# A change to a kernel

A Trainium2 kernel in raw Bass. Each change is traced through the code before it is run; then its result is given, and at the end why.

## The inputs

The reference program's inputs, by name, type and shape:

~~~text
x: float32 [128, 64, 128]
ctx_1024: float32 [128, 64, 128]
mask_BxS2_bf0: bool [128, 64]
L0_xattn_Wq: float32 [128, 1024]
L0_xattn_Wk: float32 [128, 1024]
L0_xattn_Wv: float32 [128, 1024]
L0_xattn_Wo: float32 [1024, 128]
L0_xattn_bo: float32 [128]
L0_ffn_ln_g: float32 [128]
L0_ffn_ln_b: float32 [128]
L0_ffn_rW: float32 [128, 8]
L0_ffn_rb: float32 [8]
L0_ffn_W1: float32 [8, 128, 256]
L0_ffn_b1: float32 [8, 256]
L0_ffn_W2: float32 [8, 256, 128]
L0_ffn_b2: float32 [8, 128]
~~~

## The kernel

This version passes the check below. Parts that the changes do not touch are left out, as marked.

~~~python
from contextlib import ExitStack
import concourse.bass as bass
from concourse import mybir
F32 = mybir.dt.float32
F32R = mybir.dt.float32r
BF16 = mybir.dt.bfloat16
U8 = mybir.dt.uint8
I32 = mybir.dt.int32
ALU = mybir.AluOpType
ACT = mybir.ActivationFunctionType
AX_X = mybir.AxisListType.X
P = 128
LN_EPS = 1e-5
NEG = -3.3895313892515355e38
TILE = 256
PAD_TOKEN = 20000.0
RING = 5
# ... lines 18 to 25 left out
ORDER_START = ["P2"] + [f"K{i}{a}" for i in (2, 3) for a in range(4)]
# ... lines 27 to 30 left out
def unit_owner(name):
    if name[0] == "K":
        return (0, 1) if name[2] == "0" else (1, 0)
    if name[0] == "V":
        return (2, 0)
    if name[0] == "P":
        return (2, 1)
    return {"T": (1, 0), "RZ": (1, 0), "RL": (0, 1), "RX": (0, 1)}[name if name[0] == "R" else "T"]
def total(order, who=None):
    return len(order) if who is None else sum(unit_owner(name)[who] for name in order)
class Group:
    def __init__(self, order, previous, base):
        self.order, self.previous, self.base = order, previous, base
# ... lines 44 to 47 left out
    def done(self, name, who=None):
        return self.count(who, self.order.index(name) + 1)
# ... lines 50 to 53 left out
        before = self.order[n] if n >= 0 else self.previous[n]
# ... lines 55 to 58 left out
    def bank(self, name):
        return (self.phase + self.order.index(name)) % RING
def xattn_ffn_kernel(nc, x, ctx_in, mask, Wq, Wk, Wv, Wo, bo, ln_g, ln_b, rW, rb, W1, b1, W2, b2, out):
    B, S, D = x.shape
    INNER = Wq.shape[1]
    DH = 64
    H = INNER // DH
    E, _, HF = W1.shape
    FC = HF // P
    NP = B * S // P
    GP = 4
    NG = NP // GP
    TG = GP * P
    NTOK = B * S
# ... lines 73 to 83 stand in the diff
            return es.enter_context(nc.sbuf_tensor(name, shape, dt))
        def sem(name):
            return es.enter_context(nc.semaphore(name))
        xs = sb("xs", [P, NP, D])
        c_in = sb("c_in", [P, GP, D])
        z = sb("z", [P, GP, D])
        SUB = 2 * P
        zT = [sb(f"zT{i}", [P, SUB]) for i in range(2)]
# ... lines 92 to 95 left out
        Nh = sb("Nh", [P, 2, H // 2, D], F32R)
        Nl = sb("Nl", [P, 2, H // 2, D], F32R)
        kf = sb("kf", [P, H, TG])
        kfs = [kf[:, 8 * i:8 * i + 8, :].rearrange("p h t -> p (h t)").rearrange("p (h t) -> p h t", t=2 * P)
               for i in range(2)]
        vf = [sb(f"vf{i}", [P, 2, H // 2, D]) for i in range(2)]
        pr = [sb(f"pr{i}", [P, H, S]) for i in range(2)]
        pT = sb("pT", [P, H // 2, P])
        mask_b = sb("mask_b", [P, NP, S], BF16)
        B1, B2 = FC * D, FC * D + FC
        experts = sb("experts", [P, E, 2 * HF + B2 + D])
        upper_b = sb("upper_b", [P, P], BF16)
        ones_b = sb("ones_b", [P, P], BF16)
        b2_parts = sb("b2_parts", [3, E, D], BF16)
# ... lines 110 to 118 stand in the diff
        vec_rows = sb("vec_rows", [E * FC + 2, P])
        vec_cols = sb("vec_cols", [P, E * FC + 2])
        b1c = vec_cols[:, 0:E * FC]
        gc = vec_cols[:, E * FC:E * FC + 1]
        bc = vec_cols[:, E * FC + 1:E * FC + 2]
        bc_wide = sb("bc_wide", [P, P])
        b1_sum = sb("b1_sum", [P, E * FC])
        rW_g = sb("rW_g", [P, E])
        rb_sum = sb("rb_sum", [P, E])
        rank = sb("rank", [P, E])
        region = sb("region", [P, E])
        half = sb("half", [P, 2 * GP])
# ... lines 131 to 144 left out
        wgt = sb("wgt", [P, 2, NP])
# ... lines 146 to 149 left out
        wq_s = kf[:, 0:2, :]
        wk_s = kf[:, 2:4, :]
        wv_s = kf[:, 4:6, :]
# ... lines 153 to 160 stand in the diff
        cursor = [0]
        def part(*shape):
# ... lines 163 to 165 left out
            cols = flat[:, cursor[0]:cursor[0] + n]
# ... lines 167 to 194 left out
        tile_e_i = sb("tile_e_i", [P, NT], I32)
        next_i = sb("next_i", [P, E], I32)
        ix_i = [sb(f"ix_i{i}", [P, TJ], I32) for i in range(DEEP)]
        pad_ix = sb("pad_ix", [P, DEEP, TJ])
        k_tile = sb("k_tile", [P, NB_MAX])
        slots = nc.dram_tensor("slots", [REGION * E + TILE, D + 2], F32, kind="Internal").ap()
        mixed = nc.dram_tensor("mixed", [2 * B * S + DEEP * TILE, D], F32, kind="Internal").ap()
        bank = [es.enter_context(nc.psum_tensor(f"bank{i}", [P, 512], F32)) for i in range(8)]
        ring = bank[0:RING]
        s_ps = bank[5:7]
        o_ps = bank[7]
# ... lines 206 to 215 stand in the diff
        sc_ps = sem("sc_ps")
        sm_st = sem("sm_st")
# ... lines 218 to 237 left out
        fold_ps, fold_ok = sem("fold_ps"), sem("fold_ok")
# ... lines 239 to 245 left out
        b2_ok = sem("b2_ok")
# ... lines 247 to 251 left out
        stored = sem("stored")
        block = es.enter_context(nc.Block())
# ... lines 254 to 259 stand in the diff
        start = Group(ORDER_START, None, lambda who: 0)
        tail = Group(ORDER_TAIL, ORDER_LAST,
                     lambda who: after_first(who) + total(ORDER, who) * (NG - 2) + total(ORDER_LAST, who))
        def group_of(g, first=False, last=False):
            if first:
                return Group(ORDER_FIRST, ORDER_START, lambda who: total(ORDER_START, who))
            return Group(ORDER_LAST if last else ORDER, ORDER,
                         lambda who: after_first(who) + total(ORDER, who) * (g - 1))
        @block.sync
# ... lines 269 to 279 stand in the diff
            sp.wait_ge(consts, CONSTS)
            sp.dma_start(slots[E * REGION:E * REGION + TILE, :].rearrange("(j p) c -> p j c", p=P),
                         pad_rows[:, :, :]).then_inc(pad_ok, 16)
            sp.wait_ge(st_ok, 9)
            sp.dma_start(xs[:, GP:2 * GP, :], x_t[:, GP:2 * GP, :]).then_inc(ld_x, 16)
            def load_next(gr, g, last=False):
                sp.wait_ge(unit, gr.done("P0"))
                sp.dma_start(c_in[:, :, :], c_t[:, bass.ds(g * GP + GP, GP), :]).then_inc(ld_c, 16)
                if not last:
                    sp.wait_ge(st_ok, 9 * g + 18)
                    sp.dma_start(xs[:, bass.ds(g * GP + 2 * GP, GP), :],
                                 x_t[:, bass.ds(g * GP + 2 * GP, GP), :]).then_inc(ld_x, 16)
# ... lines 292 to 324 left out
            with aligned_loop(mybir.EngineType.SP, 0, NG // 4 - 1) as gg:
                for buf in range(4):
                    g = 4 * gg + buf
                    sp.wait_ge(fin, FIN * g + FIN)
                    sp.dma_start(out_t[:, bass.ds(g * GP, GP), :], xs[:, bass.ds(g * GP, GP), :]).then_inc(stored, 16)
                    load_y(g + 4, buf)
            for g in range(NG - 4, NG):
                sp.wait_ge(fin, FIN * g + FIN)
                sp.dma_start(out_t[:, g * GP:g * GP + GP, :], xs[:, g * GP:g * GP + GP, :]).then_inc(stored, 16)
            sp.wait_ge(stored, 16 * NG)
# ... lines 335 to 343 stand in the diff
            pool.memset(group_step[:, :], float(2 * TG)).then_inc(consts, 1)
            pool.memset(pad_rows[:, :, :], 0.0).then_inc(consts, 1)
            for e in range(E):
                pool.memset(rank[:, e:e + 1], float(E - e)).then_inc(consts, 1)
                pool.memset(region[:, e:e + 1], float(REGION * e)).then_inc(consts, 1)
            pool.iota(zrow[:, :, D], pattern=[[1, GP]], base=0, channel_multiplier=2 * GP,
                      allow_small_or_imprecise_dtypes=True).then_inc(consts, 1)
            pool.iota(pad_ix[:, :, :], pattern=[[TILE, DEEP], [P, TILE // P]], base=2 * NTOK, channel_multiplier=1,
# ... lines 352 to 372 stand in the diff
                pool.tensor_tensor(idle_p[:, q:q + 1], half[:, 0:1], half[:, 0:1], ALU.mult).then_inc(idle_ok, 1)
            def deviations(m, n, dev):
                wide = m["rs"].shape[1]
                pool.tensor_tensor(m["rs"][:, :], m["ve"][:, :], half[:, 0:wide], ALU.pow).then_inc(dev, 1)
            def centre(m, src, dst, mid):
                pool.tensor_tensor(dst, src, m["mv"][:, :, 0].unsqueeze(2).to_broadcast([P, GP, D]),
                                   ALU.subtract).then_inc(mid, 1)
            def scaled(rs, src, dst, done):
                pool.tensor_tensor(dst, src, rs.unsqueeze(2).to_broadcast([P, GP, D]), ALU.mult).then_inc(done, GP)
            def prep(g, transposed=None, between=None, ahead=None):
                if transposed is not None:
                    pool.wait_ge(unit, transposed)
                rows = xs[:, bass.ds(g * GP, GP), :]
# ... lines 386 to 418 left out
            def send_rows(rows, ix, first, end):
                for q in range(first, end):
                    k, t = q // GP, q % GP
                    pool.indirect_dma_start(
                        out=slots, out_offset=bass.IndirectOffsetOnAxis(ap=ix[:, k, t:t + 1], axis=0),
                        in_=rows[:, t, :], in_offset=None).then_inc(sent, 16)
            def send_at(r, gr, name, q):
                pool.wait_ge(unit, gr.done(name))
                before_scatter(r, q)
                send_rows(zrow, slot_ix, q, q + 1)
            def send(r, rows=zrow, ix=slot_ix, upto=2 * GP):
                pool.wait_ge(zn_ok, GP * r + GP)
                if not (isinstance(r, int) and r == 0):
                    pool.wait_ge(tok_ok, r)
# ... lines 433 to 441 stand in the diff
            x1_base(0)
            send(0, upto=1)
            send_at(0, group_of(1), "V33", 1)
            send_at(0, group_of(2), "P0", 2)
            prep(3, group_of(2).done("P0"), between=lambda: send_at(0, group_of(2), "V00", 3),
# ... lines 447 to 484 left out
            pool.wait_ge(att_ps, 2 * NP)
# ... lines 486 to 488 left out
            for s in range(NT):
# ... lines 490 to 492 left out
                for j in range(TJ):
                    pool.indirect_dma_start(
                        out=mixed, out_offset=bass.IndirectOffsetOnAxis(ap=ix_i[buf][:, j:j + 1], axis=0),
                        in_=y_sb[buf][:, j, :], in_offset=None).then_inc(out_s[buf], 16)
# ... lines 497 to 509 stand in the diff
                act.activation(zT[par][:, :], ps[:, 0:SUB], ACT.Copy).then_inc(act_ev, 1)
                act.activation(cTh[par][:, :], ps[:, SUB:2 * SUB], ACT.Copy).then_inc(act_ev, 1)
            def key_unit(gr, name):
                act.wait_ge(unit, gr.done(name))
                u = 4 * (int(name[1]) % 2) + int(name[2])
# ... lines 515 to 534 stand in the diff
            def r_exp(r):
                act.wait_ge(lg_ok, r + 1)
                act.activation(rt[:, 1], rt[:, 0], ACT.Exp).then_inc(ex_ok, 1)
            def t_unit(gr, name, n, t):
# ... lines 539 to 546 stand in the diff
                if k == 0 and not (isinstance(n, int) and n < 2):
                    act.wait_ge(att_ps, 2 * n - 2)
                par_h, q4 = k // 2, k % 2
                for b in range(2):
                    act.activation(vf[par][64 * par_h:64 * par_h + 64, b, 4 * q4:4 * q4 + 4, :],
                                   ring[gr.bank(name)][64 * b:64 * b + 64, :].rearrange("p (j n) -> p j n", n=D),
                                   ACT.Copy).then_inc(act_ev, 1)
# ... lines 554 to 556 left out
                               ACT.Exp).then_inc(exped, 1)
            def group(g, first=False, last=False):
# ... lines 559 to 569 stand in the diff
                        t_unit(gr, f"T{i}0", n - 1, 0)
                    value_unit(gr, f"V{i}0", n, par)
# ... lines 572 to 581 left out
                    if keyed:
                        key_unit(gr, f"K{i}1")
                    value_unit(gr, f"V{i}2", n, par)
                    if keyed:
                        key_unit(gr, f"K{i}2")
                    if keyed and i % 2 == 1:
                        key_unit(gr, f"K{i}3")
                    value_unit(gr, f"V{i}3", n, par)
# ... lines 590 to 598 stand in the diff
                group(g)
            group(NG - 1, last=True)
            for t in range(2):
                t_unit(tail, f"T0{t}", NP - 1, t)
            r_unit(tail)
            r_exp(NG - 1)
            def hi_part(s, deep):
# ... lines 606 to 608 left out
                act.activation(z_hi[deep], bank[deep % 2][:, 0:TILE], ACT.Copy).then_inc(ch_hi, 1)
# ... lines 610 to 637 left out
            def scale_second(g, buf):
                act.wait_ge(yl[buf], 4 * (g - buf) + 16)
                for t in range(GP):
                    act.activation(y_in[buf][:, 1, t, :], y_in[buf][:, 1, t, :], ACT.Copy,
                                   scale=wgt[:, 1, bass.ds(g * GP + t, 1)]).then_inc(ysc, 1)
# ... lines 643 to 647 left out
        def _(pe):
            def split_product(ps, lh, ll, rh, rl):
# ... lines 650 to 684 stand in the diff
                    pe.wait_ge(dve_ev if before[0] else act_ev, before[1])
            def input_unit(gr, name, g, half):
                ring_free(gr, name)
                ps = ring[gr.bank(name)]
                pe.wait_ge(z_ok, GP * g + GP)
                for t in range(2):
                    pe.transpose(ps[:, t * P:(t + 1) * P], z[:, 2 * half + t, :], ident[:, :])
                pe.wait_ge(ld_c, 16 * g + 16)
# ... lines 693 to 734 left out
            def attend(n, par):
                if not (isinstance(n, int) and n == 0):
                    pe.wait_ge(att_ok, n)
                for t in range(2):
                    for j in range(4 * t, 4 * t + 4):
                        for b in range(2):
                            last = pe.matmul(o_ps[64 * b:64 * b + 64, 0:D], pT[:, j, 64 * b:64 * b + 64],
                                             vf[par][:, b, j, :], start=(j == 0), stop=(j == H // 2 - 1),
                                             skip_group_check=True)
                    last.then_inc(att_ps, 1)
            def scores(n, i):
                par, at = i // 2, P * (i % 2)
                heads = [s_ps[hf][:, :].rearrange("p (h s) -> p h s", s=S) for hf in range(2)]
                mrow = mask_b[:, n, :].unsqueeze(1).to_broadcast([P, 8, S])
# ... lines 749 to 762 stand in the diff
                toks = slice(P * (i % 2), P * (i % 2) + P)
                heads = (slice(None), k // 2, slice(4 * (k % 2), 4 * (k % 2) + 4), slice(None))
                split_product(ring[gr.bank(name)][:, :].rearrange("p (j n) -> p j n", n=D),
                              cTh[par][:, toks], cTl[par][:, toks], Nh[heads], Nl[heads]).then_inc(unit, 1)
            def key_unit(gr, name):
                ring_free(gr, name)
                u, par = 4 * (int(name[1]) % 2) + int(name[2]), 1 - int(name[1]) // 2
                for a in range(2):
                    last = split_product(ring[gr.bank(name)][:, SUB * a:SUB * (a + 1)], Ah[:, 2 * u + a, :],
                                         Al[:, 2 * u + a, :], cTh[par][:, :], cTl[par][:, :])
                last.then_inc(unit, 1)
            def group(g, first=False, last=False):
                gr, r = group_of(g, first, last), g - 1
                kept = start if first else group_of(0, True) if isinstance(g, int) and g == 1 else group_of(g - 1)
                for i in range(GP):
                    n, par = GP * g + i, i % 2
                    if f"P{i}" in gr.order:
                        input_unit(gr, f"P{i}", g + i // 2, 1 - i // 2)
                    if first and i == 0:
# ... lines 782 to 787 stand in the diff
                    keyed = not (last and i >= 2)
                    if not (first and i == 0):
                        t_half(gr, f"T{i}0", n - 1, 1 - par, 0)
                    value_unit(gr, f"V{i}0", i)
                    if keyed:
                        if i % 2 == 0:
                            pe.wait_ge(dve_ev, gr.done(f"P{i}", 1))
                        key_unit(gr, f"K{i}0")
# ... lines 796 to 805 left out
                    if keyed:
                        key_unit(gr, f"K{i}2")
                    if not (first and i == 0):
                        pe.wait_ge(act_ev, gr.done(f"T{i}1", 0))
# ... lines 810 to 812 left out
                    if keyed and i % 2 == 1:
                        key_unit(gr, f"K{i}3")
# ... lines 815 to 827 stand in the diff
                group(g)
            group(NG - 1, last=True)
            for t in range(2):
                t_half(tail, f"T0{t}", NP - 1, 1, t)
            pe.wait_ge(act_ev, tail.done("T01", 0))
            attend(NP - 1, 1)
# ... lines 834 to 886 left out
        def _(dve):
            def norm_stats(src, m, done, g):
                for t in range(GP):
                    dve.bn_stats(m["st"][:, t, :], src(t)).then_inc(done, 1)
                dve.wait_ge(done, 9 * g + 4)
                dve.memset(idle[:, :], 0.0)
                for t in range(GP):
                    dve.bn_aggr(m["mv"][:, t, :], m["st"][:, t, :]).then_inc(done, 1)
                dve.wait_ge(done, 9 * g + 8)
                dve.tensor_scalar(m["ve"][:, 0:GP], m["mv"][:, :, 1], LN_EPS, None, ALU.add).then_inc(done, 1)
            def twice_normed(r):
                dve.tensor_scalar(norm[1]["ve"][:, GP:2 * GP], norm[1]["mv"][:, :, 1], 1.0 + LN_EPS, LN_EPS * LN_EPS,
                                  ALU.mult, ALU.add).then_inc(s2_ok, 1)
# ... lines 900 to 962 stand in the diff
                                  ALU.subtract).then_inc(dve_ev, 1)
            def key_unit(gr, name):
                dve.wait_ge(unit, gr.done(name))
                u, par = 4 * (int(name[1]) % 2) + int(name[2]), 1 - int(name[1]) // 2
                dve.tensor_copy(kfs[par][:, 2 * u:2 * u + 2, :],
                                ring[gr.bank(name)].rearrange("p (h t) -> p h t", h=2)).then_inc(dve_ev, 1)
            def add_attention(n):
                dve.wait_ge(att_ps, 2 * n + 2)
                dve.tensor_tensor(xs[:, n, :], o_ps[:, 0:D], xs[:, n, :], ALU.add).then_inc(att_ok, 1)
            def shift_half(n, par, t):
                hs = slice(8 * t, 8 * t + 8)
                src = s_ps[t][:, :].rearrange("p (h s) -> p h s", s=S)
                dve.wait_ge(sc_ps, 2 * n + t + 1)
# ... lines 976 to 1060 left out
            def group(g, first=False, last=False):
                gr, r = group_of(g, first, last), g - 1
                second = isinstance(g, int) and g == 1
                kept = group_of(0, True) if second else group_of(g - 1)
                for i in range(GP):
                    n, par = GP * g + i, i % 2
                    if not (first and i < 2):
                        if i == 2:
                            dve.wait_ge(bo_ok, g + 1)
# ... lines 1070 to 1075 stand in the diff
                        twice_normed(r)
                    if i == 2 and not first and not second:
# ... lines 1078 to 1080 left out
                    if i == 3 and not first:
                        route_a(gr, r, first=second)
                    if not (first and i < 2):
                        dve.wait_ge(unit, (gr if i else kept).done(f"T{i - 1 if i else 3}1"))
                    shift_half(n, par, 0)
                    shift_half(n, par, 1)
                    if f"K{i}0" in gr.order:
                        key_unit(gr, f"K{i}0")
                    if i == 3 and not first:
# ... lines 1090 to 1108 stand in the diff
                group(g)
            group(NG - 1, last=True)
            add_attention(NP - 2)
            add_attention(NP - 1)
            dve.wait_ge(att_ok, NP)
            norm_stats(lambda t: xs[:, (NG - 1) * GP + t, :], norm[1], s1_ok, NG - 1)
            twice_normed(NG - 1)
            dve.wait_ge(r1_ok, NG)
            for t in range(GP):
                dve.tensor_scalar(zlast[:, t, 0:D], xs[:, (NG - 1) * GP + t, :], norm[1]["mv"][:, t, 0:1],
                                  norm[1]["rs"][:, GP + t:GP + t + 1], ALU.subtract, ALU.mult).then_inc(zn_ok, 1)
# ... lines 1120 to 1150 left out
            step(dve.tensor_scalar(tile_code, tile_e, -1.0, float(E), ALU.mult, ALU.add))
# ... lines 1152 to 1154 left out
            route_b(NG - 1)
            dve.wait_ge(fold_ps, 2)
# ... lines 1157 to 1163 stand in the diff
                src = experts[:, bass.ds(e, 1), :].rearrange("p a c -> p (a c)")
                if not isinstance(s, int) or s >= DEEP:
                    dve.wait_ge(dn_ps, s - DEEP + 1)
                dve.tensor_copy(w_r[deep], src[:, 0:2 * HF]).then_inc(wc_ok, 1)
                dve.tensor_copy(w_f[deep], src[:, 2 * HF:2 * HF + B2]).then_inc(wc_ok, 1)
                dve.tensor_copy(w_b[deep][:, :], b2_parts[:, bass.ds(e, 1), :].rearrange("p a d -> p (a d)")).then_inc(
                    wc_ok, 1)
            def lo_part(s, deep):
# ... lines 1172 to 1174 left out
                dve.tensor_tensor(z_lo[deep], bank[deep % 2][:, 0:TILE], z_hi[deep].bitcast(F32),
                                  ALU.subtract).then_inc(cl_lo, 1)
# ... lines 1177 to 1183 left out
            def places(s, deep):
# ... lines 1185 to 1202 left out
            def add_experts(g, buf):
# ... lines 1204 to 1211 left out
                base = xs[:, bass.ds(g * GP, GP), :]
# ... lines 1213 to 1238 left out
~~~

## The check

Each version is built for the chip and then run in the instruction-level simulator with its race detector on. The run must end, and the outputs must be finite and agree with the reference within bounds. A version can fail by a data race, a semaphore race, a deadlock, NaN or inf, wrong values, a read of memory that it has not written, or a refusal by the build. The simulator fills memory that was never written with NaN and refuses most reads of bytes that still belong to an earlier tile. The race detector takes semaphore waits and drains, with what follows from them, as order. Queue order serves between TensorE's matmuls and transposes, except in the row-tile case below; on another engine it does not order a compute instruction's write after an earlier compute instruction's read, whatever the distance. It also counts as data races, when nothing orders them, two engines on one PSUM bank and 32-partition quadrant, reads included; two matmuls from different row tiles of one tiling mode into one bank and quadrant; and two Pool instructions in which different Q7 cores both read or both write the same 16 partitions, the cores being counted from each operand's start partition. A wait on an engine's compute instruction covers its earlier compute instructions. Most reads of SBUF or PSUM bytes last written under another tensor's name are refused, padding included.

## Change 1, to the kernel above

~~~diff
--- before.py
+++ after.py
@@ -73,11 +73,12 @@
     REGION = NTOK + TILE
     NB_MAX = NTOK // TILE
     NT = 2 * NTOK // TILE + E
+    HS = S // 2
     assert S == 64 and D == P and H == 16 and E == 8 and FC == 2 and NG == 16 and NT % 8 == 0
     x_t = x.rearrange("(n two) s d -> (two s) n d", two=2)
     c_t = ctx_in.rearrange("(n two) s d -> (two s) n d", two=2)
     out_t = out.rearrange("(n two) s d -> (two s) n d", two=2)
-    CONSTS = 9 + 2 * E + 3 + 7
+    CONSTS = 8 + 2 * E + 3 + 4
     TAB_NEXT, TAB_ALL = 1, 19
     with ExitStack() as es:
         def sb(name, shape, dt=F32):
@@ -110,9 +111,9 @@
         not_first = sb("not_first", [3, 2])
         ident = sb("ident", [P, P])
         ident_b = sb("ident_b", [P, P], BF16)
+        turned_b = sb("turned_b", [P, P], BF16)
         causal = sb("causal", [P, P])
         causal_q = sb("causal_q", [P, S])
-        sel2 = sb("sel2", [2, P], BF16)
         bo_b = sb("bo_b", [P, D])
         rb_b = sb("rb_b", [P, E])
         rW_s = sb("rW_s", [P, E])
@@ -153,8 +154,8 @@
         wo_s = kf[:, 6:8, :].rearrange("p a (j n) -> p (a j) n", n=D)
         wT = kf[:, 8:14, :].rearrange("p (w a) (j n) -> p w (a j) n", w=3, n=P)
         mask_raw = es.enter_context(nc.sbuf_tensor("mask_raw", [2, NP, S], U8))
-        mask_row = vf[0][0:2, :, :, :].rearrange("p a j n -> p (a j n)").bitcast(BF16).rearrange(
-            "p (n s) -> p n s", s=S)
+        mask_all = sb("mask_all", [P, NP, S], U8)
+        warm_b = sb("warm_b", [P, 512], BF16)
         w1_raw = vf[1][:, :, :, :].rearrange("p a j n -> p (a j n)").rearrange("p (e f) -> p e f", f=HF)
         zlast = pr[0][:, :, :].rearrange("p h s -> p (h s)")[:, 0:GP * (D + 2)].rearrange("p (t c) -> p t c", t=GP)
         flat = kf[:, :, :].rearrange("p h t -> p (h t)")
@@ -206,10 +207,11 @@
         ld_w = [sem(f"ld_w{i}") for i in range(4)]
         ld_c = sem("ld_c")
         ld_m, ld_v, ld_e, ld_x, ld_b = (sem(n) for n in ("ld_m", "ld_v", "ld_e", "ld_x", "ld_b"))
-        consts, pro_t, pro_tc, pro_m, pro_h, pro_l = (
-            sem(n) for n in ("consts", "pro_t", "pro_tc", "pro_m", "pro_h", "pro_l"))
-        mrow_ok, mk_ps, mk_ok, cq_ok, vec_ps, vec_ok, w1_ok = (
-            sem(n) for n in ("mrow_ok", "mk_ps", "mk_ok", "cq_ok", "vec_ps", "vec_ok", "w1_ok"))
+        consts, id_ok, pro_t, pro_ta, pro_td, pro_m, pro_h, pro_l = (
+            sem(n) for n in ("consts", "id_ok", "pro_t", "pro_ta", "pro_td", "pro_m", "pro_h", "pro_l"))
+        e1_ok = sem("e1_ok")
+        warm_ok, mk_ok, cq_ok, vec_ps, vec_ok, w1_ok = (
+            sem(n) for n in ("warm_ok", "mk_ok", "cq_ok", "vec_ps", "vec_ok", "w1_ok"))
         unit = sem("unit")
         act_ev = sem("act_ev")
         dve_ev = sem("dve_ev")
@@ -254,6 +256,10 @@
         def aligned_loop(engine, first, end):
             return nc.Fori(first, end, engines=[engine], head_slot={engine: 0})
         ROUTE = 23
+        T_BANK = (0, 1, 2, 3, 5, 6)
+        F_BANK = (4, 5, 6, 7, 7, 5, 6, 7)
+        def quarter(k):
+            return slice(4 * (k // 2 % 2), 4 * (k // 2 % 2) + 4)
         FIN = GP + 1
         def after_first(who):
             return total(ORDER_START, who) + total(ORDER_FIRST, who)
@@ -269,11 +275,11 @@
         def _(sp):
             sp.dma_start(wq_s, Wq.rearrange("d (a n) -> d a n", a=2)).then_inc(ld_w[0], 16)
             sp.dma_start(wk_s, Wk.rearrange("d (a n) -> d a n", a=2)).then_inc(ld_w[1], 16)
+            sp.dma_start(xs[:, 0:GP, :], x_t[:, 0:GP, :]).then_inc(ld_x, 16)
+            sp.dma_start(c_in[:, :, :], c_t[:, 0:GP, :]).then_inc(ld_c, 16)
             sp.dma_start(wv_s, Wv.rearrange("d (a n) -> d a n", a=2)).then_inc(ld_w[2], 16)
             sp.dma_start(wo_s, Wo.rearrange("(j p) n -> p j n", p=P)).then_inc(ld_w[3], 16)
-            sp.dma_start(xs[:, 0:GP, :], x_t[:, 0:GP, :]).then_inc(ld_x, 16)
-            sp.dma_start(c_in[:, :, :], c_t[:, 0:GP, :]).then_inc(ld_c, 16)
-            sp.dma_start(w1_raw, W1.rearrange("e d f -> d e f")).then_inc(ld_e, 16)
+            sp.dma_start(experts[:, :, 0:HF], W1.rearrange("e d f -> d e f")).then_inc(ld_e, 16)
             for e in range(E):
                 sp.dma_start(experts[:, e, 2 * HF:2 * HF + FC * D].rearrange("p (c n) -> p c n", n=D),
                              W2[e].rearrange("(c p) n -> p c n", p=P)).then_inc(ld_e, 16)
@@ -335,9 +341,11 @@
         @block.gpsimd
         def _(pool):
             pool.memset(ident[:, :], 0.0).then_inc(consts, 1)
+            pool.wait_ge(consts, 1)
+            pool.affine_select(out=ident[:, :], in_=ident[:, :], compare_op=ALU.not_equal, fill=1.0,
+                               base=0, pattern=[[-1, P]], channel_multiplier=1).then_inc(id_ok, 1)
             pool.memset(ident_b[:, :], 0.0).then_inc(consts, 1)
             pool.memset(causal[:, :], 0.0).then_inc(consts, 1)
-            pool.memset(sel2[:, :], 1.0).then_inc(consts, 1)
             pool.memset(half[:, :], -0.5).then_inc(consts, 1)
             pool.memset(upper_b[:, :], 1.0).then_inc(consts, 1)
             pool.memset(ones_b[:, :], 1.0).then_inc(consts, 1)
@@ -352,21 +360,14 @@
                       allow_small_or_imprecise_dtypes=True).then_inc(consts, 1)
             pool.iota(k_tile[:, :], pattern=[[TILE, NB_MAX]], base=0, channel_multiplier=0,
                       allow_small_or_imprecise_dtypes=True).then_inc(consts, 1)
-            pool.wait_ge(consts, CONSTS - 7)
+            pool.wait_ge(consts, CONSTS - 4)
             pool.memset(pad_rows[:, :, D:D + 1], PAD_TOKEN).then_inc(consts, 1)
             pool.affine_select(out=upper_b[:, :], in_=upper_b[:, :], compare_op=ALU.is_gt, fill=0.0,
                                base=0, pattern=[[1, P]], channel_multiplier=-1).then_inc(consts, 1)
-            pool.affine_select(out=ident[:, :], in_=ident[:, :], compare_op=ALU.not_equal, fill=1.0,
-                               base=0, pattern=[[-1, P]], channel_multiplier=1).then_inc(consts, 1)
             pool.affine_select(out=ident_b[:, :], in_=ident_b[:, :], compare_op=ALU.not_equal, fill=1.0,
                                base=0, pattern=[[-1, P]], channel_multiplier=1).then_inc(consts, 1)
             pool.affine_select(out=causal[:, :], in_=causal[:, :], compare_op=ALU.is_ge, fill=NEG,
                                base=0, pattern=[[-1, P]], channel_multiplier=1).then_inc(consts, 1)
-            pool.affine_select(out=sel2[:, :], in_=sel2[:, :], compare_op=ALU.is_ge, fill=0.0,
-                               base=0, pattern=[[1, P]], channel_multiplier=-S).then_inc(consts, 1)
-            pool.wait_ge(consts, CONSTS - 1)
-            pool.affine_select(out=sel2[:, :], in_=sel2[:, :], compare_op=ALU.is_ge, fill=0.0,
-                               base=S - 1, pattern=[[-1, P]], channel_multiplier=S).then_inc(consts, 1)
             def before_scatter(r, q=0):
                 if not (isinstance(r, int) and r == 0):
                     pool.wait_ge(idle_ok, 2 * GP * (r - 1) + q + 1)
@@ -433,9 +434,19 @@
                 pool.wait_ge(ix_ok, r + 1)
                 before_scatter(r)
                 send_rows(rows, ix, 0, upto)
+            def split_w1():
+                pool.wait_ge(ld_e, 16 * (E + 1))
+                pool.wait_ge(vec_ok, 1)
+                high, low = experts[:, :, 0:HF], experts[:, :, HF:2 * HF]
+                pool.tensor_scalar(low, high, gc, None, ALU.mult).then_inc(e1_ok, 1)
+                pool.wait_ge(e1_ok, 1)
+                pool.tensor_copy(high.bitcast(F32R), low).then_inc(e1_ok, 1)
+                pool.wait_ge(e1_ok, 2)
+                pool.tensor_tensor(low.bitcast(F32R), low, high, ALU.subtract).then_inc(e1_ok, 1)
             pool.wait_ge(ld_v, 16 * 7)
             prep(0)
             prep(1, group_of(0, True).done("P0"))
+            split_w1()
             prep(2, group_of(1).done("P0"))
             x1_centre(0, first=True)
             z2_rows(0, first=True)
@@ -497,13 +508,17 @@
         @block.scalar
         def _(act):
             act.dma_start(mask_raw[:, :, :], mask.rearrange("(n two) s -> two n s", two=2)).then_inc(ld_m, 16)
+            act.wait_ge(ld_m, 16)
+            for two in range(2):
+                act.dma_start(mask_all[64 * two:64 * two + 64, :, :],
+                              mask_raw[two:two + 1, :, :].to_broadcast([S, NP, S])).then_inc(ld_m, 16)
             act.dma_start(vec_rows[0:E * FC, :], b1.rearrange("e (c p) -> (e c) p", p=P)).then_inc(ld_v, 16)
             act.dma_start(vec_rows[E * FC:E * FC + 1, :], ln_g.rearrange("(a d) -> a d", a=1)).then_inc(ld_v, 16)
             act.dma_start(vec_rows[E * FC + 1:E * FC + 2, :], ln_b.rearrange("(a d) -> a d", a=1)).then_inc(ld_v, 16)
             act.dma_start(bo_b[:, :], bo.rearrange("(a d) -> a d", a=1).to_broadcast([P, D])).then_inc(ld_v, 16)
             act.dma_start(rb_b[:, :], rb.rearrange("(a d) -> a d", a=1).to_broadcast([P, E])).then_inc(ld_v, 16)
             act.dma_start(rW_s[:, :], rW).then_inc(ld_v, 16)
-            act.dma_start(experts[:, :, 2 * HF + B2:], b2.rearrange("(a e) d -> a e d", a=1).to_broadcast([P, E, D])).then_inc(ld_v, 16)
+            act.dma_start(experts[0:3, :, 2 * HF + B2:], b2.rearrange("(a e) d -> a e d", a=1).to_broadcast([3, E, D])).then_inc(ld_v, 16)
             def input_unit(gr, name, par):
                 act.wait_ge(unit, gr.done(name))
                 ps = ring[gr.bank(name)]
@@ -515,20 +530,23 @@
                 par = 1 - int(name[1]) // 2
                 act.activation(kfs[par][:, 2 * u:2 * u + 2, :],
                                ring[gr.bank(name)].rearrange("p (h t) -> p h t", h=2), ACT.Copy).then_inc(act_ev, 1)
-            for k in range(3):
+            def turned(k):
                 act.wait_ge(pro_t, k + 1)
                 act.activation(wT[:, k // 2, 4 * (k % 2):4 * (k % 2) + 4, :],
-                               bank[k].rearrange("p (j n) -> p j n", n=P), ACT.Copy).then_inc(pro_tc, 1)
+                               bank[T_BANK[k]].rearrange("p (j n) -> p j n", n=P), ACT.Copy).then_inc(pro_ta, 1)
             Ap = Ah[:, :, :].rearrange("p (q two) d -> p two q d", two=2)
-            for k in range(8):
+            def folded(k):
                 act.wait_ge(pro_m, k + 1)
-                src = bank[k].rearrange("p (j n) -> p j n", n=D)
+                src = bank[F_BANK[k]].rearrange("p (j n) -> p j n", n=D)
                 if k < 4:
-                    act.activation(Ap[:, k // 2, 4 * (k % 2):4 * (k % 2) + 4, :], src, ACT.Copy,
-                                   scale=DH ** -0.5).then_inc(pro_h, 1)
+                    act.activation(Ap[:, k % 2, quarter(k), :], src, ACT.Copy, scale=DH ** -0.5).then_inc(pro_h, 1)
                 else:
-                    act.activation(Nh[:, (k - 4) // 2, 4 * (k % 2):4 * (k % 2) + 4, :], src,
-                                   ACT.Copy).then_inc(pro_h, 1)
+                    act.activation(Nh[:, k % 2, quarter(k), :], src, ACT.Copy).then_inc(pro_h, 1)
+            for k in range(3):
+                turned(k)
+            for k in range(4):
+                folded(k)
+            turned(4)
             def r_unit(gr):
                 act.wait_ge(unit, gr.done("RZ"))
                 act.activation(z2T[:, :], ring[gr.bank("RZ")][:, :], ACT.Copy).then_inc(act_ev, 1)
@@ -539,8 +557,9 @@
                 act.wait_ge(unit, gr.done(name))
                 if not (isinstance(n, int) and n == 0):
                     act.wait_ge(att_ps, 2 * n + t - 1)
-                act.activation(pT[:, 4 * t:4 * t + 4, :], ring[gr.bank(name)].rearrange("p (j n) -> p j n", n=P),
-                               ACT.Copy).then_inc(act_ev, 1)
+                src = ring[gr.bank(name)].rearrange("p (jb x q) -> p jb x q", x=2, q=HS)
+                dst = pT[:, 4 * t:4 * t + 4, :].rearrange("p j (b x q) -> p (j b) x q", b=2, x=2)
+                act.activation(dst, src[:, :, ::-1, :] if t else src, ACT.Copy).then_inc(act_ev, 1)
             def value_unit(gr, name, n, par):
                 act.wait_ge(unit, gr.done(name))
                 k = int(name[2])
@@ -559,11 +578,6 @@
                 gr, r = group_of(g, first, last), g - 1
                 for i in range(GP):
                     n, par = GP * g + i, i % 2
-                    if first and i < 2:
-                        if i == 0:
-                            act.wait_ge(mk_ps, 8)
-                        else:
-                            act.wait_ge(w1_ok, 5)
                     if i % 2 == 0 and not (last and i == 2):
                         input_unit(gr, f"P{i}", 1 - i // 2)
                     if not (first and i == 0):
@@ -590,9 +604,15 @@
                     if keyed and i % 2 == 0:
                         key_unit(gr, f"K{i}3")
             input_unit(start, "P2", 0)
-            for name in ORDER_START[1:]:
-                if unit_owner(name)[0]:
-                    key_unit(start, name)
+            key_unit(start, "K21")
+            folded(4)
+            folded(5)
+            key_unit(start, "K22")
+            key_unit(start, "K23")
+            folded(6)
+            folded(7)
+            for k in range(1, 4):
+                key_unit(start, f"K3{k}")
             group(0, first=True)
             group(1)
             with aligned_loop(mybir.EngineType.Activation, 2, NG - 1) as g:
@@ -650,35 +670,39 @@
                 pe.matmul(ps, lh, rh, start=True, stop=False)
                 pe.matmul(ps, lh, rl, start=False, stop=False)
                 return pe.matmul(ps, ll, rh, start=False, stop=True)
-            pe.wait_ge(consts, CONSTS)
-            for k in range(6):
+            def turn(k):
                 w = (wq_s, wk_s, wv_s)[k // 2]
                 pe.wait_ge(ld_w[k // 2], 16)
                 for j in range(4):
-                    last = pe.transpose(bank[k][:, j * P:(j + 1) * P], w[:, k % 2, j * P:(j + 1) * P], ident[:, :])
+                    last = pe.transpose(bank[T_BANK[k]][:, j * P:(j + 1) * P], w[:, k % 2, j * P:(j + 1) * P],
+                                        ident[:, :])
                 last.then_inc(pro_t, 1)
-            pe.wait_ge(pro_tc, 6)
-            pe.wait_ge(ld_w[3], 16)
-            for k in range(8):
-                hp, q4 = (k // 2) % 2, k % 2
-                rows = slice(64 * hp, 64 * hp + 64)
-                if k == 4:
-                    pe.wait_ge(ld_v, 16 * 7)
-                    pe.transpose(bank[7][:, 0:E * FC + 2], vec_rows[:, :],
-                                 ident[0:E * FC + 2, 0:E * FC + 2]).then_inc(vec_ps, 1)
-                if k == 7:
-                    pe.wait_ge(vec_ok, 1)
+            def fold(k):
                 for q in range(4):
-                    j = 4 * q4 + q
-                    lhs = wT[rows, 1, j, :] if k < 4 else wT[rows, 2, j, :]
-                    rhs = wT[rows, 0, j, :] if k < 4 else wo_s[rows, j, :]
-                    last = pe.matmul(bank[k][:, q * D:(q + 1) * D], lhs, rhs, start=True, stop=True)
-                last.then_inc(pro_m, 1)
-            pe.wait_ge(mrow_ok, 2)
-            for k in range(8):
-                pe.wait_ge(pro_l, k + 1)
-                pe.matmul(bank[k][:, :].rearrange("p (n s) -> p n s", s=S), sel2[:, :],
-                          mask_row[:, 8 * k:8 * k + 8, :], start=True, stop=True).then_inc(mk_ps, 1)
+                    for half in range(2):
+                        j = quarter(k).start + q
+                        rows = slice(64 * half, 64 * half + 64)
+                        lhs = wT[rows, 1 if k < 4 else 2, j, :]
+                        rhs = wT[rows, 0, j, :] if k < 4 else wo_s[rows, j, :]
+                        last = pe.matmul(bank[F_BANK[k + half]][:, q * D:(q + 1) * D], lhs, rhs, start=True, stop=True)
+                        if q == 3:
+                            last.then_inc(pro_m, 1)
+            def warm(times):
+                for _ in range(times):
+                    pe.matmul(bank[7][:, :], warm_b[:, 0:P], warm_b[:, :], start=True, stop=True)
+            pe.wait_ge(warm_ok, 1)
+            warm(9)
+            pe.wait_ge(id_ok, 1)
+            for k in range(4):
+                turn(k)
+            warm(2)
+            pe.wait_ge(pro_ta, 3)
+            pe.wait_ge(pro_td, 1)
+            for k in (0, 2):
+                fold(k)
+            for k in range(4, 6):
+                pe.wait_ge(pro_l, k - 2)
+                turn(k)
             def ring_free(gr, name):
                 before = gr.freed(name)
                 if before is not None:
@@ -749,14 +773,22 @@
                 for hf in range(2):
                     if not (isinstance(n, int) and n == 0):
                         pe.wait_ge(shifted, 2 * n + hf - 1)
-                    pe.matmul(heads[hf], ident_b[:, :], mrow, start=True, stop=False, skip_group_check=True)
+                    pe.matmul(heads[hf], (ident_b, turned_b)[hf][:, :], mrow, start=True, stop=False,
+                              skip_group_check=True)
+                def block_product(hf, b, late_q, late_k):
+                    place, q, k = 64 * b + HS * (late_q ^ hf), at + 64 * b + HS * late_q, at + 64 * b + HS * late_k
+                    return pe.matmul(heads[hf][place:place + HS, :, HS * late_k:HS * late_k + HS],
+                                     zT[par][:, q:q + HS], kfs[par][:, 8 * hf:8 * hf + 8, k:k + HS],
+                                     start=False, stop=True, skip_group_check=True)
                 for hf in range(2):
                     for b in range(2):
-                        cols = slice(at + 64 * b, at + 64 * b + 64)
-                        last = pe.matmul(heads[hf][64 * b:64 * b + 64], zT[par][:, cols],
-                                         kfs[par][:, 8 * hf:8 * hf + 8, cols],
-                                         start=False, stop=True, skip_group_check=True)
-                    last.then_inc(sc_ps, 1)
+                        for late_q in range(2):
+                            block_product(hf, b, late_q, 0)
+                for b in range(2):
+                    for hf in range(2):
+                        last = block_product(hf, b, 1, 1)
+                        if b == 1:
+                            last.then_inc(sc_ps, 1)
             def value_unit(gr, name, i):
                 ring_free(gr, name)
                 k, par = int(name[2]), i // 2
@@ -782,6 +814,8 @@
                         pe.wait_ge(fold_ok, 1)
                     if i % 2 == 0:
                         keys = kept if i == 0 else gr
+                        if i == 0:
+                            pe.wait_ge(mk_ok, g + 1)
                         pe.wait_ge(act_ev, keys.done("K33" if i == 0 else "K13", 0))
                         pe.wait_ge(dve_ev, keys.done("K30" if i == 0 else "K10", 1))
                     scores(n, i)
@@ -815,13 +849,29 @@
                     value_unit(gr, f"V{i}3", i)
                     if keyed and i % 2 == 0:
                         key_unit(gr, f"K{i}3")
-            pe.wait_ge(mk_ok, 8)
             input_unit(start, "P2", 0, 0)
+            pe.wait_ge(ld_v, 16 * 7)
+            pe.wait_ge(pro_l, 4)
+            pe.transpose(bank[7][:, 0:E * FC + 2], vec_rows[:, :],
+                         ident[0:E * FC + 2, 0:E * FC + 2]).then_inc(vec_ps, 1)
+            pe.wait_ge(act_ev, start.done("P2", 0))
+            pe.wait_ge(dve_ev, start.done("P2", 1))
+            pe.wait_ge(ld_w[3], 16)
+            pe.wait_ge(pro_ta, 4)
+            pe.wait_ge(pro_td, 2)
+            for k in range(2):
+                key_unit(start, f"K2{k}")
+            pe.wait_ge(vec_ok, 1)
+            fold(4)
+            for k in range(2, 4):
+                key_unit(start, f"K2{k}")
+            pe.wait_ge(pro_l, 5)
+            fold(6)
+            for k in range(4):
+                key_unit(start, f"K3{k}")
             pe.wait_ge(vec_ok, 2)
-            pe.matmul(bank[6][:, 0:E], bc_wide[:, :], rW_s[:, :], start=True, stop=True).then_inc(fold_ps, 1)
-            pe.wait_ge(dve_ev, start.done("P2", 1))
-            for name in ORDER_START[1:]:
-                key_unit(start, name)
+            pe.wait_ge(pro_l, 8)
+            pe.matmul(bank[7][:, 0:E], bc_wide[:, :], rW_s[:, :], start=True, stop=True).then_inc(fold_ps, 1)
             group(0, first=True)
             group(1)
             with aligned_loop(mybir.EngineType.PE, 2, NG - 1) as g:
@@ -900,63 +950,45 @@
             def prep_stats(g):
                 dve.wait_ge(ld_x, 16 * g + 16)
                 norm_stats(lambda t: xs[:, g * GP + t, :], norm[0], st_ok, g)
-            for k in range(3, 6):
+            def turned(k):
                 dve.wait_ge(pro_t, k + 1)
                 dve.tensor_copy(wT[:, k // 2, 4 * (k % 2):4 * (k % 2) + 4, :],
-                                bank[k].rearrange("p (j n) -> p j n", n=P)).then_inc(pro_tc, 1)
-            def split_w1(k):
+                                bank[T_BANK[k]].rearrange("p (j n) -> p j n", n=P)).then_inc(pro_td, 1)
+            def split_b2(k):
+                b2 = experts[0:3, :, 2 * HF + B2:]
                 if k == 0:
-                    dve.wait_ge(ld_e, 16 * (E + 1))
-                    dve.tensor_scalar(w1_raw, w1_raw, gc, None, ALU.mult).then_inc(w1_ok, 1)
-                elif k == 1:
-                    dve.wait_ge(w1_ok, 3)
-                    dve.tensor_copy(experts[:, :, 0:HF].bitcast(F32R), w1_raw).then_inc(w1_ok, 1)
+                    dve.tensor_scalar(not_first[:, :], upper_b[0:3, 1:3], 1.0, None, ALU.subtract).then_inc(b2_ok, 1)
+                elif k % 2 == 1:
+                    dve.wait_ge(b2_ok, k)
+                    dve.tensor_copy(b2_parts[:, :, :], b2).then_inc(b2_ok, 1)
                 else:
-                    dve.wait_ge(w1_ok, 4)
-                    dve.tensor_tensor(experts[:, :, HF:2 * HF].bitcast(F32R), w1_raw, experts[:, :, 0:HF],
-                                      ALU.subtract).then_inc(w1_ok, 1)
-            def split_b2():
-                dve.tensor_scalar(not_first[:, :], upper_b[0:3, 1:3], 1.0, None, ALU.subtract).then_inc(b2_ok, 1)
-                b2 = experts[0:3, :, 2 * HF + B2:]
-                for k in range(2):
-                    dve.tensor_copy(b2_parts[:, :, :], b2).then_inc(b2_ok, 1)
-                    dve.wait_ge(b2_ok, 2 * k + 2)
-                    dve.scalar_tensor_tensor(out=b2, in0=b2_parts[:, :, :], scalar=not_first[:, k:k + 1], in1=b2,
-                                             op0=ALU.mult, op1=ALU.add).then_inc(b2_ok, 1)
-                    dve.wait_ge(b2_ok, 2 * k + 3)
-                dve.tensor_copy(b2_parts[:, :, :], b2).then_inc(b2_ok, 1)
-            prep_stats(0)
-            dve.wait_ge(ld_m, 16)
-            for k in range(2):
-                dve.tensor_scalar(mask_row[:, 32 * k:32 * k + 32, :], mask_raw[:, 32 * k:32 * k + 32, :], NEG, None,
-                                  ALU.mult).then_inc(mrow_ok, 1)
-            dve.wait_ge(consts, CONSTS)
-            for b in range(2):
-                dve.tensor_copy(causal_q[64 * b:64 * b + 64, :],
-                                causal[64 * b:64 * b + 64, 64 * b:64 * b + 64]).then_inc(cq_ok, 1)
+                    dve.wait_ge(b2_ok, k)
+                    dve.scalar_tensor_tensor(out=b2, in0=b2_parts[:, :, :], scalar=not_first[:, k // 2 - 1:k // 2],
+                                             in1=b2, op0=ALU.mult, op1=ALU.add).then_inc(b2_ok, 1)
             Ahp = Ah[:, :, :].rearrange("p (q two) d -> p two q d", two=2)
             Alp = Al[:, :, :].rearrange("p (q two) d -> p two q d", two=2)
-            for k in range(8):
+            def folded(k):
                 dve.wait_ge(pro_h, k + 1)
-                src = bank[k].rearrange("p (j n) -> p j n", n=D)
-                js = slice(4 * (k % 2), 4 * (k % 2) + 4)
+                src = bank[F_BANK[k]].rearrange("p (j n) -> p j n", n=D)
+                js = quarter(k)
                 if k < 4:
-                    dve.scalar_tensor_tensor(out=Alp[:, k // 2, js, :], in0=src, scalar=DH ** -0.5,
-                                             in1=Ahp[:, k // 2, js, :].bitcast(F32), op0=ALU.mult,
+                    dve.scalar_tensor_tensor(out=Alp[:, k % 2, js, :], in0=src, scalar=DH ** -0.5,
+                                             in1=Ahp[:, k % 2, js, :].bitcast(F32), op0=ALU.mult,
                                              op1=ALU.subtract).then_inc(pro_l, 1)
                 else:
-                    dve.tensor_tensor(Nl[:, (k - 4) // 2, js, :], src, Nh[:, (k - 4) // 2, js, :].bitcast(F32),
+                    dve.tensor_tensor(Nl[:, k % 2, js, :], src, Nh[:, k % 2, js, :].bitcast(F32),
                                       ALU.subtract).then_inc(pro_l, 1)
-                if k == 3:
-                    dve.wait_ge(vec_ps, 1)
-                    dve.tensor_copy(vec_cols[:, :], bank[7][:, 0:E * FC + 2]).then_inc(vec_ok, 1)
-                    dve.wait_ge(vec_ok, 1)
-                    dve.tensor_copy(bc_wide[:, :], bc.to_broadcast([P, P])).then_inc(vec_ok, 1)
-            dve.wait_ge(cq_ok, 2)
-            for k in range(8):
-                dve.wait_ge(mk_ps, k + 1)
-                dve.tensor_tensor(mask_b[:, 8 * k:8 * k + 8, :], bank[k].rearrange("p (n s) -> p n s", s=S),
-                                  causal_q[:, :].unsqueeze(1).to_broadcast([P, 8, S]), ALU.min).then_inc(mk_ok, 1)
+            dve.memset(warm_b[:, :], 0.5).then_inc(warm_ok, 1)
+            turned(3)
+            prep_stats(0)
+            for k in range(4):
+                folded(k)
+            turned(5)
+            def masks(g):
+                pairs = bass.ds(g * GP, GP)
+                dve.scalar_tensor_tensor(out=mask_b[:, pairs, :], in0=mask_all[:, pairs, :], scalar=NEG,
+                                         in1=causal_q[:, :].unsqueeze(1).to_broadcast([P, GP, S]), op0=ALU.mult,
+                                         op1=ALU.min).then_inc(mk_ok, 1)
             def input_unit(gr, name, par):
                 dve.wait_ge(act_ev, gr.done(name, 0))
                 dve.tensor_tensor(cTl[par][:, :], ring[gr.bank(name)][:, SUB:2 * SUB], cTh[par][:, :].bitcast(F32),
@@ -1070,6 +1102,8 @@
                         add_attention(n - 2)
                     if i == 0 and not last:
                         prep_stats(g + 1)
+                        if not first:
+                            masks(g + 1)
                     if i == 1 and not first:
                         dve.wait_ge(att_ok, GP * g)
                         norm_stats(lambda t: xs[:, r * GP + t, :], norm[1], s1_ok, r)
@@ -1090,19 +1124,34 @@
                         route_c(gr, r)
                     normalize_half(n, par, 0)
                     normalize_half(n, par, 1)
-                    if first and i == 0:
-                        for k in range(3):
-                            split_w1(k)
-                        dve.wait_ge(ld_v, 16 * 7)
-                        split_b2()
+                    if first:
+                        if i == 0:
+                            dve.wait_ge(ld_v, 16 * 7)
+                            split_b2(0)
+                        split_b2(i + 1)
+                    if second and i == 0:
+                        split_b2(5)
             input_unit(start, "P2", 0)
+            dve.wait_ge(vec_ps, 1)
+            dve.tensor_copy(vec_cols[:, :], bank[7][:, 0:E * FC + 2]).then_inc(vec_ok, 1)
+            dve.wait_ge(vec_ok, 1)
+            dve.tensor_copy(bc_wide[:, :], bc.to_broadcast([P, P])).then_inc(vec_ok, 1)
+            key_unit(start, "K20")
+            for k in range(4, 8):
+                folded(k)
+            dve.wait_ge(consts, CONSTS)
+            for b in range(2):
+                dve.tensor_copy(causal_q[64 * b:64 * b + 64, :],
+                                causal[64 * b:64 * b + 64, 64 * b:64 * b + 64]).then_inc(cq_ok, 1)
+            dve.wait_ge(cq_ok, 2)
+            dve.wait_ge(ld_m, 48)
+            masks(0)
+            masks(1)
+            key_unit(start, "K30")
             dve.wait_ge(fold_ps, 1)
-            dve.tensor_tensor(rb_sum[:, :], bank[6][:, 0:E], rb_b[:, :], ALU.add).then_inc(fold_ok, 1)
+            dve.tensor_tensor(rb_sum[:, :], bank[7][:, 0:E], rb_b[:, :], ALU.add).then_inc(fold_ok, 1)
             dve.tensor_scalar(rW_g[:, :], rW_s[:, :], gc, None, ALU.mult).then_inc(w1_ok, 1)
             dve.tensor_copy(next_slot[:, :], region[:, :]).then_inc(w1_ok, 1)
-            for name in ORDER_START[1:]:
-                if unit_owner(name)[1]:
-                    key_unit(start, name)
             group(0, first=True)
             group(1)
             with aligned_loop(mybir.EngineType.DVE, 2, NG - 1) as g:
@@ -1157,7 +1206,8 @@
             dve.tensor_tensor(experts[:, :, 2 * HF + B1:2 * HF + B2],
                               bank[6][:, 0:E * FC].rearrange("p (e c) -> p e c", c=FC),
                               b1c.rearrange("p (e c) -> p e c", c=FC), ALU.add).then_inc(w1_ok, 1)
-            dve.wait_ge(w1_ok, 6)
+            dve.wait_ge(w1_ok, 3)
+            dve.wait_ge(e1_ok, 3)
             dve.wait_ge(b2_ok, 6)
             def weights(s, deep):
                 e = dve.value_load(tile_e_i[0:1, bass.ds(s, 1)], min_val=0, max_val=E - 1)
~~~

### Trace

1. Hunks in order.
 - Setup: `HS = S // 2` (32); `CONSTS` becomes 8+16+3+4 = 31.
 - SBUF names: `turned_b` [128,128] bf16 added, `sel2` removed; `mask_all`, `warm_b` added, `mask_row` removed.
 - Semaphores: `id_ok`, `pro_ta`, `pro_td`, `e1_ok`, `warm_ok` added; `pro_tc`, `mrow_ok`, `mk_ps` removed.
 - Tables: `T_BANK`, `F_BANK`, `quarter`.
 - SP: x and c loads moved earlier; W1 goes straight to `experts[:, :, 0:HF]`.
 - Pool: `ident` built first under `id_ok`; `sel2` steps gone; `split_w1` moved here.
 - ACT: `mask_all` broadcast DMAs, b2 to 3 partitions, `turned`/`folded`, permuted `t_unit`, waits in `group` removed, new start order.
 - PE: `turn`, `fold`, `warm`, `scores` by 32-row blocks, `mk_ok` wait, new start order.
 - DVE: `split_b2` stages, `masks(g)`, new start order; tail waits `w1_ok` 3 and `e1_ok` 3.

2. `CONSTS`. Memsets on `consts`: ident, ident_b, causal, half, upper_b, ones_b, group_step, pad_rows = 8. Rank and region add 16, iotas 3: 27 = CONSTS-4. Then the pad_rows column and three affine_selects (upper_b, ident_b, causal) give 31. The count balances, and it contains exactly the Pool writes printed.

3. First-writer list for new names. `warm_b`: DVE `dve.memset(warm_b[:, :], 0.5).then_inc(warm_ok, 1)`, PE waits `warm_ok` 1. `mask_all`: two ACT DMAs, DVE waits `ld_m` 48. `turned_b`: the diff names it twice, in `turned_b = sb("turned_b", [P, P], BF16)` and in `pe.matmul(heads[hf], (ident_b, turned_b)[hf][:, :], mrow, start=True, ...)`. Does any line write it? The Pool hunk writes ident, ident_b, causal and upper_b only. The ACT and DVE hunks write none of it. Lines left out of both versions are untouched, and the name did not exist before, so none of them can name it. The ACT `turned(k)` is a function writing `wT`, not this buffer. No writer exists.

4. When is that read met? `group(0, first=True)`, i = 0 calls `scores(0, 0)`. For hf = 1 the stationary operand is all 128x128 of `turned_b`, never written, so holding the simulator's NaN fill. The product goes to `s_ps[1]` (bank 6) with `start=True`, on every schedule. The intended content can be read off `place = 64 * b + HS * (late_q ^ hf)`: a permutation swapping 32-row halves. It needs a build step that is absent.

5. Can an earlier fault be met in the prologue? PSUM first.
 - `turn(0..3)` fill banks 0-3; `fold(0)` fills 4 and 5, `fold(2)` 6 and 7. The two 64-row halves are different row tiles, but `F_BANK[k + half]` sends them to different banks.
 - `turn(4)` writes bank 5 after `pro_l` 2 (folded 0 and 1 read); `turn(5)` writes bank 6 after `pro_l` 3.
 - The vec transpose uses bank 7 after `pro_l` 4. `fold(4)` uses banks 7 and 5 after `vec_ok` 1 and `pro_ta` 4. `fold(6)` uses 6 and 7 after `pro_l` 5 and `pro_td` 2. The bias matmul takes bank 7 after `pro_l` 8.
 Each reuse has its wait.

6. SBUF overlays on `kf`. K20..K23 write kfs[0] pairs 0..7, kf heads 0-3 (wq, wk), long since transposed. K30, K31 write heads 4-5 (wv), read by turns 4 and 5. K32, K33 write heads 6-7 (`wo_s`), last read by `fold(6)`, which precedes the K3 units on PE; MATMULs complete in program order per the Trainium skill's TensorE page, so the `unit` wait covers the fold. `wT` at heads 8-13 is read last by those folds too.

7. Does the start order hang? `warm` waits only on DVE's first memset. `turned(0..2)` and `turned(3)` follow `pro_t` 1 to 4; folds give `pro_m` 4, ACT `pro_h` 4, DVE `pro_l` 4; `turned(4)` and `turned(5)` complete `pro_ta` 4 and `pro_td` 2. P2 needs z from Pool's `prep(0)`, whose statistics come from `prep_stats(0)` before `folded`. DVE then does P2, vec_cols, K20, folded(4..7); PE does K20, K21, fold(4), matching ACT's K21, folded(4), folded(5). No cycle shows among the printed lines.

8. Did PE lose the order on `ident_b` with its `consts` wait? `pe.wait_ge(mk_ok, g + 1)` replaces it: DVE waits `consts` CONSTS before `masks(0)`. mk_ok runs 1, 2 at start, 3 in group 1, and masks(15) in g = 14 gives 16 for the last group. Covered.

9. `split_w1`: e1_ok 1, 2, 3 with waits between the dependent steps, gc ordered by `vec_ok` 1, W1 by `ld_e` 16*(E+1). `split_b2`: b2_ok reaches 6 in stages 0..5. `w1_ok` now ends at 3: rW_g, next_slot, the bias sum. The broadcast mask DMAs start after `ld_m` 16. Whether hidden lines wait on removed counts cannot be read, but nothing here fails before group 0.

10. Weighing: the prologue closes; the certain fault is the read of `turned_b` in the first `scores`, with no writer anywhere. NaN in the scores would only be its consequence. The forecast is a read of never-written memory, at the hf = 1 mask matmul of pair 0.

Verdict before the run: it reads memory that it has not written, or goes out of bounds (chance of passing: 3 in 100).

### Result

The version was refused by the build.

~~~text
ValueError: Cannot broadcast partition dimension for SBTensorHandle or PSumTensorHandle
  line 1285, in kernel: xattn_ffn_kernel(nc, *args)
  line 508, in xattn_ffn_kernel: @block.scalar
  line 514, in _: mask_raw[two:two + 1, :, :].to_broadcast([S, NP, S])).then_inc(ld_m, 16)
~~~

## Trying a fix

The build stops at line 514: `mask_raw[two:two + 1, :, :].to_broadcast([S, NP, S])` stretches one partition of an SBUF tensor over 64, which `SBTensorHandle` refuses. The change set this off by filling `mask_all` from `mask_raw`; step 9 checked only the order of those DMAs. The repair must supply a source that may repeat: the DRAM `mask`, as `bo` and `rb` are broadcast. Then `mask_raw`, its load and its wait have no printed use, and two DMAs give `ld_m` 32, not 48.

Behind it stands step 3's fault, `turned_b` without a writer. It must be `ident_b` with each pair of 32-column halves exchanged. DVE suits: it already waits for `CONSTS`, and PE's `mk_ok` wait covers its earlier writes. `cq_ok` then ends at 4.

~~~diff
--- before.py
+++ after.py
@@ -154,5 +154,4 @@
         wo_s = kf[:, 6:8, :].rearrange("p a (j n) -> p (a j) n", n=D)
         wT = kf[:, 8:14, :].rearrange("p (w a) (j n) -> p w (a j) n", w=3, n=P)
-        mask_raw = es.enter_context(nc.sbuf_tensor("mask_raw", [2, NP, S], U8))
         mask_all = sb("mask_all", [P, NP, S], U8)
         warm_b = sb("warm_b", [P, 512], BF16)
@@ -508,9 +507,8 @@
         @block.scalar
         def _(act):
-            act.dma_start(mask_raw[:, :, :], mask.rearrange("(n two) s -> two n s", two=2)).then_inc(ld_m, 16)
-            act.wait_ge(ld_m, 16)
+            mask_t = mask.rearrange("(n two) s -> two n s", two=2)
             for two in range(2):
                 act.dma_start(mask_all[64 * two:64 * two + 64, :, :],
-                              mask_raw[two:two + 1, :, :].to_broadcast([S, NP, S])).then_inc(ld_m, 16)
+                              mask_t[two:two + 1, :, :].to_broadcast([S, NP, S])).then_inc(ld_m, 16)
             act.dma_start(vec_rows[0:E * FC, :], b1.rearrange("e (c p) -> (e c) p", p=P)).then_inc(ld_v, 16)
             act.dma_start(vec_rows[E * FC:E * FC + 1, :], ln_g.rearrange("(a d) -> a d", a=1)).then_inc(ld_v, 16)
@@ -1144,6 +1142,10 @@
                 dve.tensor_copy(causal_q[64 * b:64 * b + 64, :],
                                 causal[64 * b:64 * b + 64, 64 * b:64 * b + 64]).then_inc(cq_ok, 1)
-            dve.wait_ge(cq_ok, 2)
-            dve.wait_ge(ld_m, 48)
+            straight = ident_b[:, :].rearrange("p (b x q) -> p b x q", b=2, x=2)
+            swapped = turned_b[:, :].rearrange("p (b x q) -> p b x q", b=2, x=2)
+            for late in range(2):
+                dve.tensor_copy(swapped[:, :, late, :], straight[:, :, 1 - late, :]).then_inc(cq_ok, 1)
+            dve.wait_ge(cq_ok, 4)
+            dve.wait_ge(ld_m, 32)
             masks(0)
             masks(1)
~~~

The two mask loads now repeat a DRAM row, a form the kernel already uses, and both must land before `ld_m` reaches 32. The two copies fill all 128 columns of `turned_b` before `masks(0)` raises `mk_ok`. Space falls by `mask_raw`. The remaining risks are the reversed slice `::-1` in `t_unit`, which the build has not reached, and left-out lines that may rest on removed waits. On balance a pass is likely. Chance of passing: 72 in 100.

The patched version passed the check.

The run confirms that the patched version builds and passes; it was not run on a chip. It cures the refused broadcast by reading `mask` from DRAM. The `turned_b` copies went in with it, so neither hunk was tested alone. Given up is the single load into `mask_raw`, whose rows were to be repeated on chip. Pool could copy `ident_b` into `turned_b` instead. Its printed wait, `CONSTS - 4`, comes before the `ident_b` select, so the copies would follow a further wait for `consts` at 31. With two copies on `consts`, `CONSTS` would become 33 and the first wait would stay at 27. That form was not run.

## Why change 1 failed

The deciding rule is the message's own: an SBUF or PSUM handle may not be broadcast along its partitions. The Trainium skill's SBUF page gives a related reason for compute engines, whose operands take partitions from dim 0, stepping exactly one row; it is not the rule that fired on this DMA source. Before the change, matmuls with `sel2` spread the two mask rows over the partitions.

On a chip. The build refuses this version, so no program exists and nothing reaches a chip.

The trace in hindsight. Step 3 missed the fault that the build reports. It checked who writes `mask_all`, but not whether the source was a legal operand; step 9's remark on `ld_m` 16 settles order alone. Step 9's "nothing here fails before group 0" and step 10's "the prologue closes" are false, because the build refuses a call in the ACT prologue. The forecast of a read of never-written memory therefore named the wrong failure.

The missing writer for `turned_b`, found in step 3 and followed in step 4, can be read off the code as a second fault, but the build stops before any matmul executes, so its effect was not run. The patched version supplies that writer.

Step 6 says K20 to K23 write "pairs 0..7". They write entries 0 to 7 of `kfs[0]`, four pairs; its conclusion about `kf` heads 0-3 holds.

Two lists in the trace are too narrow. Step 2's "exactly the Pool writes printed" overlooks, among others, the `ident` select, which counts on `id_ok`; its total of 31 holds. Step 3's "only" overlooks, among others, Pool's writes to `half`, `ones_b`, `pad_rows` and `experts`; none of them is `turned_b`, so its conclusion holds.

To carry over. When a change adds a `to_broadcast`, find whether the source is a DRAM or an SBUF/PSUM tensor and which dim grows: an SBUF or PSUM handle cannot be widened along dim 0, while the DRAM sources here can. Do this for DMA sources as well as for compute operands.
